# A change to a kernel

A Trainium2 kernel in raw Bass. Each change is traced through the code before it is run; then its result is given, and at the end why.

## The inputs

From the reference program:

~~~python
kernel_name = 'mk_metaformer_d1_conv_nchw256_r4_f57372'
_drawn_inputs = setup_inputs
def setup_inputs(seed: int=0):
    np.random.seed(seed)
    _w = jnp.asarray
    def _rec_inputs():
        import jax
        import jax.numpy as jnp
        _gk = jax.random.key(seed)
        x = -7.109e-05 + 0.9999 * jax.random.normal(jax.random.fold_in(_gk, 1), (16, 64, 32, 32), jnp.float32)
        return x
    x = _rec_inputs()
    def _L0_conv_setup():
        import jax, jax.numpy as jnp
        import numpy as np
        B, C, H, W_ = (16, 64, 32, 32)
        key = jax.random.key(seed)
        k1, k2 = jax.random.split(key)
        x = jax.random.normal(k1, (B, C, H, W_), dtype=jnp.float32)
        Wm = jax.random.normal(k2, (C, C), dtype=jnp.float32) * (1.0 / np.sqrt(C))
        b = jnp.zeros((C,), dtype=jnp.float32)
        return {'x': x, 'W': Wm, 'b': b}
    _L0_conv_all = _L0_conv_setup()
    _L0_conv_in = {k: v for k, v in _L0_conv_all.items() if k in ('W', 'b')}
    del _L0_conv_all
    def _L0_ffn_setup():
        import math
        import jax, jax.numpy as jnp
        import numpy as np
        CAPACITY_FACTOR = 1.25
        key = jax.random.key(seed)
        ks = jax.random.split(key, 5)
        B, L, D, F, E = (8, 2048, 64, 256, 8)
        h = jax.random.normal(ks[0], (B, L, D), dtype=jnp.float32)
        gate_w = jax.random.normal(ks[1], (D, E), dtype=jnp.float32) * 0.02
        gate_b = jnp.zeros((E,), dtype=jnp.float32)
        w1 = jax.random.normal(ks[2], (E, D, F), dtype=jnp.float32) * (1.0 / math.sqrt(D))
        b1 = jnp.zeros((E, F), dtype=jnp.float32)
        w2 = jax.random.normal(ks[3], (E, F, D), dtype=jnp.float32) * (1.0 / math.sqrt(F))
        b2 = jnp.zeros((E, D), dtype=jnp.float32)
        return {'h': h, 'gate_w': gate_w, 'gate_b': gate_b, 'w1': w1, 'b1': b1, 'w2': w2, 'b2': b2}
    _L0_ffn_all = _L0_ffn_setup()
    _L0_ffn_in = {k: v for k, v in _L0_ffn_all.items() if k in ('gate_w', 'gate_b', 'w1', 'b1', 'w2', 'b2')}
    del _L0_ffn_all
    return {'x': x, 'L0_conv_W': _L0_conv_in['W'], 'L0_conv_b': _L0_conv_in['b'], 'L0_ffn_gate_w': _L0_ffn_in['gate_w'], 'L0_ffn_gate_b': _L0_ffn_in['gate_b'], 'L0_ffn_w1': _L0_ffn_in['w1'], 'L0_ffn_b1': _L0_ffn_in['b1'], 'L0_ffn_w2': _L0_ffn_in['w2'], 'L0_ffn_b2': _L0_ffn_in['b2']}
def setup_inputs(seed=0):
    import zlib
    import numpy as np
    out = dict(_drawn_inputs(seed))
    spreads = {'L0_conv_b': (0.0, 0.529),
     'L0_ffn_gate_b': (0.0, 0.1),
     'L0_ffn_b1': (0.0, 0.8),
     'L0_ffn_b2': (0.0, 0.8)}
    factors = {}
    for name, (base, spread) in spreads.items():
        noise = np.random.default_rng([zlib.crc32(name.encode()), seed]).standard_normal(out[name].shape)
        drawn = base * np.exp(spread * noise) if base else spread * noise
        out[name] = jnp.asarray(drawn.astype(out[name].dtype))
    for name, factor in factors.items():
        out[name] = (out[name] * factor).astype(out[name].dtype)
    return out
~~~

## The kernel

This version passes the check below. Parts that the changes do not touch are left out, as marked.

~~~python
import concourse.bass as bass
from concourse import mybir
from contextlib import ExitStack
NB, C, HW = 16, 64, 1024
P = 128
NG = NB // 2
TT = HW // P
S = 2 * TT
E, F = 8, 256
NTOK = NB * HW
CAP = -(-NTOK * 5 // (4 * E))
SLOTS = E * CAP
ROW = C + 2
ST = CAP // P
UT = 4
NU = ST // UT
YG = 8
SIDE = 32
LAG = 6
RING = 12
class Group:
    def __init__(self, loop, offset):
        self.g = 2 * loop + offset
        self.u = offset % 2
        self.half = loop + offset // 2
class Turn:
    def __init__(self, loop, offset, front=True, back=True, ahead=True):
        self.i = 2 * loop + offset
        self.front = Group(loop, offset) if front else None
        self.back = Group(loop, offset - 1) if back else None
        self.ahead = Group(loop, offset + 1) if ahead else None
UNITS = [(0, 0, UT // 2), (0, UT // 2, UT // 2)] + [(e, UT * j, UT) for j in range(NU) for e in range(E)][1:]
def loads_of(n):
    return sum(UNITS[m][0] == UNITS[n][0] for m in range(n + 1))
def build(nc, x, conv_w, conv_b, gate_w, gate_b, w1, b1, w2, b2, const, dft, out):
    fp32, bf16, u32, i32 = mybir.dt.float32, mybir.dt.bfloat16, mybir.dt.uint32, mybir.dt.int32
    ALU, ACT, AX = mybir.AluOpType, mybir.ActivationFunctionType, mybir.AxisListType
    slot_rows = nc.dram_tensor("slot_rows", (SLOTS, ROW), fp32, kind="Internal").ap()
    token_out = nc.dram_tensor("token_out", (NTOK, C), fp32, kind="Internal").ap()
    x_rows = x.rearrange("b c h w -> (b c) (h w)")
    out_rows = out.rearrange("b c h w -> (b c) (h w)")
    with ExitStack() as ctx:
        def sb(name, shape, dt=fp32):
            return ctx.enter_context(nc.sbuf_tensor(name, shape, dt))
        def ps(name, shape):
            return ctx.enter_context(nc.psum_tensor(name, shape, fp32))
        def sem(name):
            return ctx.enter_context(nc.semaphore(name))
        kc = sb("kc", [P, const.shape[1]])
        at = 0
        views = []
        for width in (P, P, P, P, 2 * P, 4, P, P, S):
            views.append(kc[:, at:at + width])
            at += width
        ident, centre, before, ones, dft_rows, own_q, scan_keep, e_less_8, token_of = views
        dft_cols = sb("dft_cols", [4 * S, 2, C])
# ... lines 57 to 71 left out
        warm = sb("warm", [P, 4 * P], bf16)
        x_all = sb("x_all", [P, E, ST, C])
        x_cells = x_all[:].rearrange("p e s c -> p (e s c)")
        meta_all = sb("meta_all", [P, E, ST, 2])
        empty_row = x_cells[:, E * ST * C - ST * ROW:].rearrange("p (s c) -> p s c", c=ROW)
        zero_row = sb("zero_row", [P, S, C])
        x_in = [sb(f"x_in{i}", [P, HW]) for i in range(2)]
        x_tiles = [x_cells[:, at:at + HW].rearrange("p (t c) -> p t c", t=TT) for at in (4 * HW, 5 * HW)]
        sq1 = sb("sq1", [P, S, C])
        xn = sb("xn", [P, S, C])
# ... lines 82 to 99 left out
        col = sb("col", [C, NB])
        ys_all = sb("ys_all", [P, RING, UT, C])
        cf_diag = ys_all[0:C, 0:4, :, :].rearrange("p b i c -> p (b i) c")
        cf_all = sb("cf_all", [P, NG, 2 * C])
# ... lines 104 to 115 left out
        expo = sb("expo", [P, 2, E, TT])
        den = sb("den", [P, S])
        pick = sb("pick", [P, S])
        hot = sb("hot", [P, 2, E, TT])
        run = sb("run", [P, 2, E, TT], bf16)
        counts_held = sb("counts_held", [P, E], i32)
        carry = sb("carry", [P, E])
        start = sb("start", [P, 2, E])
        place = sb("place", [P, 2, E, TT])
        own = sb("own", [P, 2, E, TT])
        rank = sb("rank", [P, S])
        slot_f = sb("slot_f", [P, S])
        over = sb("over", [P, S])
        token_f = sb("token_f", [P, S])
        token_i = sb("token_i", [P, S], i32)
        rows = [sb(f"rows{i}", [P, S, ROW]) for i in range(2)]
        slots = [sb(f"slots{i}", [P, S], u32) for i in range(2)]
        xT = [sb(f"xT{i}", [P, 2 * P]) for i in range(2)]
        hid = [sb(f"hid{i}", [P, 2, 2, 2 * P]) for i in range(2)]
        yT = [sb(f"yT{i}", [P, 2 * P]) for i in range(2)]
        bad = sb("bad", [P, UT, C])
        neg = sb("neg", [P, UT, C])
        pos = sb("pos", [P, UT, C])
        edge = sb("edge", [P, UT, C])
        edge_free = sb("edge_free", [P, 1])
        pool_mark = sb("pool_mark", [P, 1])
        ys = [ys_all[:, b, :, :] for b in range(RING)]
        def flat(tile):
            return tile[:].rearrange("p s c -> p (s c)")[:, 0:HW]
        y_in = [x_in[0][:], x_in[1][:], flat(rows[0]), flat(rows[1])] + [x_cells[:, at:at + HW]
                                                                         for at in range(0, 4 * HW, HW)]
        o_sb = [flat(mix), flat(sq2), flat(x1), flat(xn), flat(sq1), flat(zero_row), x_cells[:, 6 * HW:7 * HW], x1T[:]]
        psX = ps("psX", [P, HW])
        psC = ps("psC", [P, HW])
        psD = ps("psD", [P, HW])
        psT = ps("psT", [P, 512])
        psM = ps("psM", [P, 512])
# ... lines 153 to 172 left out
        setup_done = sem("setup_done")
        empty_set = sem("empty_set")
        slot_init = sem("slot_init")
        token_init = sem("token_init")
# ... lines 177 to 214 left out
        numbered = sem("numbered")
# ... lines 216 to 218 left out
        rows_done = sem("rows_done")
        slots_done = sem("slots_done")
        rows_out = [sem(f"rows_out{i}") for i in range(2)]
        dve_step = sem("dve_step")
        slot_loaded = [sem(f"slot_loaded{i}") for i in range(E)]
# ... lines 224 to 230 left out
        counts_ready = sem("counts_ready")
        y_free = sem("y_free")
        y_done = sem("y_done")
        y_out = [sem(f"y_out{i}") for i in range(RING)]
        y_loaded = [sem(f"y_loaded{i}") for i in range(YG)]
        out_turned = sem("out_turned")
        out_added = sem("out_added")
        stored = [sem(f"stored{i}") for i in range(YG)]
        N_CONST = 2 * 16
        N_WEIGHTS = 8 * 16
        N_SETUP = 4
        FIRST_STEPS = 8
        TURN_STEPS = 25
        LAST_STEPS = 18
        SET_STEPS = 4
        A_STEPS = SET_STEPS + FIRST_STEPS + (NG - 1) * TURN_STEPS - 1 + LAST_STEPS
        PIX_STEPS = 10
        def centred(G):
            return 1 if isinstance(G.g, int) and G.g == 0 else G.g + 2
        def turned(G):
            return 2 if isinstance(G.g, int) and G.g == 0 else G.g + 3
        TURNED, UP, DOWN, BACK = (1, 4, 7, 9, 9), (2, 6, 9), (3, 8), (5, 9)
        def step_of(eager, ahead, n):
            if isinstance(n, int) and n < len(eager):
                return eager[n]
            return n + ahead
        def slots_turned(n):
            return step_of(TURNED, 5, n)
        def hid_made(n):
            return step_of(UP, 7, n)
        def y_made(n):
            return step_of(DOWN, 8, n)
        def y_turned(n):
            return step_of(BACK, 9, n)
        def wait_past(engine, semaphore, value):
            if not isinstance(value, int) or value > 0:
                engine.wait_ge(semaphore, value)
        def each_turn(engine, body):
            body(Turn(0, 0, back=False))
            body(Turn(0, 1))
            body(Turn(0, 2))
            with engine.Fori(1, NG // 2 - 1) as k:
                for o in range(2):
                    body(Turn(k, 1 + o))
            body(Turn(0, NG - 1, ahead=False))
            body(Turn(0, NG, front=False, ahead=False))
        def each_out(engine, body):
            for b in range(YG):
                body(b, 0, b)
        block = ctx.enter_context(nc.Block())
        @block.sync
        def _(sp):
            sp.dma_start(x_in[0][:], x_rows[0:P, :]).then_inc(x_loaded[0], 16)
            sp.dma_start(kc[:, 2 * P:], const[:, 2 * P:]).then_inc(const_in, 16)
            sp.dma_start(dft_cols[:], dft.rearrange("k (a n) -> k a n", a=2)).then_inc(const_in, 16)
            sp.dma_start(gb8[:], gate_b.partition_broadcast(P)).then_inc(weights_in, 16)
            sp.dma_start(cw[:], conv_w).then_inc(weights_in, 16)
            sp.dma_start(cb[:], conv_b.rearrange("(a n) -> a n", a=1)).then_inc(weights_in, 16)
            sp.dma_start(b_rows[0:2 * E, :], b1.rearrange("e (h f) -> (e h) f", h=2)).then_inc(weights_in, 16)
            for a in range(2):
                sp.dma_start(b_rows[2 * E:, a * C:(a + 1) * C], b2).then_inc(weights_in, 16)
            sp.wait_ge(gw_zero, 1)
            for h in range(2):
                sp.dma_start(gw[h * C:(h + 1) * C, h * E:(h + 1) * E], gate_w).then_inc(weights_in, 16)
            sp.dma_start(x_in[1][:], x_rows[P:2 * P, :]).then_inc(x_loaded[1], 16)
            sp.wait_ge(empty_set, 2)
            for e in range(E):
                sp.dma_start(slot_rows[e * CAP:(e + 1) * CAP, :].rearrange("(p j) c -> p j c", p=P),
                             empty_row).then_inc(slot_init, 16)
            def load_x(k, u):
                if isinstance(k, int) and k == 0 and u == 0:
                    sp.wait_ge(x_ready, turned(Group(0, 0)))
                else:
                    sp.wait_ge(x_sorted, 2 * k + u)
                sp.dma_start(x_in[u][:], x_rows[bass.ds((2 * k + u + 2) * P, P), :]).then_inc(x_loaded[u], 16)
            for u in range(2):
                load_x(0, u)
            for g in range(NG):
                sp.dma_start(token_out[g * S * P:(g + 1) * S * P, :].rearrange("(p j) c -> p j c", p=P),
                             zero_row[:]).then_inc(token_init, 16)
            with sp.Fori(1, NG // 2 - 1) as k:
                for u in range(2):
                    load_x(k, u)
            for a in range(2):
                sp.dma_start(w1_all[a * C:(a + 1) * C, :, :], w1.rearrange("e d f -> d e f")).then_inc(w_loaded, 16)
            sp.dma_start(w2_all[:].rearrange("f e h c -> f (e h) c"),
                         w2.rearrange("e (h f) c -> f (e h) c", h=2)).then_inc(w_loaded, 16)
            for u in range(2):
                sp.wait_ge(rows_out[u], NG // 2 * S * 16)
            def load_slots(n):
                e, at, tiles = UNITS[n]
                here = slot_rows[e * CAP + at * P:e * CAP + (at + tiles) * P, :].rearrange("(i p) c -> p i c", p=P)
                sp.dma_start(x_all[:, e, at:at + tiles, :], here[:, :, 0:C]).then_inc(slot_loaded[e], 16)
                sp.dma_start(meta_all[:, e, at:at + tiles, :], here[:, :, C:]).then_inc(meta_loaded[e], 16)
            for n, (e, at, tiles) in enumerate(UNITS):
                wait_past(sp, slot_loaded[e], 16 * (loads_of(n) - 1))
                wait_past(sp, meta_loaded[e], 16 * (loads_of(n) - 1))
                load_slots(n)
            def load_y(g, u):
                sp.dma_start(y_in[u], token_out[bass.ds(g * S * P, S * P), :]
                             .rearrange("(p j) c -> p (j c)", p=P)).then_inc(y_loaded[u], 16)
            sp.wait_ge(y_free, len(UNITS))
            for b in range(YG // 2):
                load_y(b, b)
            sp.wait_ge(step_mm, slots_turned(len(UNITS) - 1))
            for b in range(YG // 2, YG):
                load_y(b, b)
            for b in range(YG):
                sp.wait_ge(stored[b], NG // YG * 16)
        @block.gpsimd
        def _(pool):
            nc.gpsimd.iota(token_i[:], pattern=[[1, S]], base=0, channel_multiplier=S).then_inc(token_counted, 1)
            pool.wait_ge(const_in, N_CONST)
            pool.wait_ge(centre_in, 16)
            pool.wait_ge(cf_col_done, 1)
            nc.gpsimd.tensor_tensor(cf_diag[:, 2:NB, :], cf_col[:, 2:NB].unsqueeze(2).to_broadcast([C, NB - 2, C]),
                                    ident[0:C, 0:C].unsqueeze(1).to_broadcast([C, NB - 2, C]),
                                    ALU.mult).then_inc(diag_rest, 1)
            pool.wait_ge(slot_init, E * 16)
            def start(work):
                pool.sem_inc(work, 1)
            last_slot = pool.alloc_register("last_slot")
            pool.reg_mov(last_slot, SLOTS - 1)
            last_token = pool.alloc_register("last_token")
            pool.reg_mov(last_token, NTOK - 1)
            def dispatch(T):
                G = T.back
                if G is None:
                    return
                pool.wait_ge(slots_done, G.g + 1)
                pool.wait_ge(rows_done, G.g + 1)
                pool.wait_ge(numbered, G.g + 1)
                start(dispatching)
                for s in range(S):
                    pool.indirect_dma_start(
                        out=slot_rows, out_offset=bass.IndirectOffsetOnAxis(ap=slots[G.u][:, s:s + 1], axis=0),
                        in_=rows[G.u][:, s, :], in_offset=None,
                        bounds_check=last_slot, oob_is_err=False).then_inc(rows_out[G.u], 16)
            for g in range(NG):
                dispatch(Turn(0, g + 1))
            nc.gpsimd.memset(pool_mark[:], 0.0).then_inc(all_sent, 1)
            pool.wait_ge(token_init, NG * 16)
            pool.wait_ge(counts_ready, 1)
            held = [pool.value_load(counts_held[0:1, e:e + 1], min_val=0, max_val=NTOK) for e in range(E)]
            sent = [pool.alloc_register(f"sent{b}") for b in range(RING)]
            for b in range(RING):
                pool.reg_mov(sent[b], 0)
            def landed(n):
                b = n % RING
                pool.wait_ge(y_out[b], sent[b])
                pool.sem_inc(y_free, 1)
            def send(n):
                e, at, count = UNITS[n]
                b = n % RING
                ids = meta_all[:, e, at:at + count, :].bitcast(u32)
                def scatter(tiles):
                    pool.wait_ge(y_done, n + 1)
                    start(scattering)
                    for i in tiles:
                        pool.indirect_dma_start(
                            out=token_out, out_offset=bass.IndirectOffsetOnAxis(ap=ids[:, i, 1:2], axis=0),
                            in_=ys[b][:, i, :], in_offset=None,
                            bounds_check=last_token, oob_is_err=False).then_inc(y_out[b], 16)
                    pool.reg_add(sent[b], sent[b], 16 * len(tiles))
                for tiles in ((0, 1), (2, 3))[:count // 2]:
                    if n < RING and tiles[0] == 0:
                        scatter(tiles)
                    else:
                        with pool.If(held[e] > P * (at + tiles[0])):
                            scatter(tiles)
                if n >= LAG:
                    landed(n - LAG)
            for n in range(len(UNITS)):
                send(n)
            for n in range(len(UNITS) - LAG, len(UNITS)):
                landed(n)
        @block.scalar
        def _(act):
# ... lines 409 to 412 left out
            def square_ahead(G):
                act.wait_ge(x_ready, centred(G))
                wait_past(act, squares_summed[0], G.g)
                nc.scalar.activation(sq1[:].rearrange("p s c -> p (s c)"), psC[:], ACT.Square).then_inc(squared1, 1)
            def rough_root(G, norm):
                act.wait_ge(squares_summed[norm], G.g + 1)
                nc.scalar.activation(logvar[norm][:], squares[norm][:], ACT.Ln, bias=eps[norm][:, 0:1],
                                     scale=1.0 / C).then_inc(log_done[norm], 1)
                act.wait_ge(log_done[norm], G.g + 1)
                nc.scalar.activation(root[norm][:], logvar[norm][:], ACT.Exp, scale=-0.5).then_inc(root_done[norm], 1)
            def sort_x(G):
                act.wait_ge(x_loaded[G.u], 16 * (G.half + 1))
                if not (isinstance(G.g, int) and G.g < 3):
                    act.wait_ge(x_ready, G.g + 1)
                nc.scalar.copy(x_tiles[G.u], x_in[G.u][:].rearrange("q (p t) -> q t p", t=TT)).then_inc(x_sorted, 1)
# ... lines 428 to 479 left out
            def take_turned(n):
                (e, at, tiles), w = UNITS[n], n % 2
                act.wait_ge(step_mm, slots_turned(n))
                nc.scalar.copy(xT[w][:, 0:tiles // 2 * P], (psT, psM)[w][:, 0:tiles // 2 * P]).then_inc(xT_done, 1)
            def relu(n):
                (e, at, tiles), w = UNITS[n], n % 2
                act.wait_ge(step_mm, hid_made(n))
                for half in range(2):
                    last = nc.scalar.activation(
                        hid[w][:, half, :, 0:tiles // 2 * P],
                        (psX, psC)[w][:].rearrange("p (a h n) -> p h a n", a=2, h=2)[:, half, :, 0:tiles // 2 * P],
                        ACT.Relu, bias=b_cols[:, 2 * e + half:2 * e + half + 1])
                last.then_inc(hid_done, 1)
            def take_y(n):
                (e, at, tiles), w = UNITS[n], n % 2
                act.wait_ge(step_mm, y_made(n))
                nc.scalar.activation(yT[w][:, 0:tiles // 2 * P], psD[:, 512 * w:512 * w + tiles // 2 * P], ACT.Identity,
                                     bias=b_cols[:, 2 * E + e:2 * E + e + 1]).then_inc(yT_done, 1)
# ... lines 498 to 513 left out
            def store(g, k, b):
                act.wait_ge(out_added, g + 1)
                act.dma_start(out_rows[bass.ds(g * P, P), :], o_sb[b]).then_inc(stored[b], 16)
            each_out(act, store)
        @block.vector
        def _(dve):
            nc.vector.memset(warm[:], 0.0).then_inc(warm_set, 1)
            nc.vector.memset(gw[:], 0.0).then_inc(gw_zero, 1)
            for norm, value in enumerate((1e-6, 1e-5)):
                nc.vector.memset(eps[norm][:], value).then_inc(eps_set, 1)
            nc.vector.memset(zero_row[:], 0.0).then_inc(empty_set, 1)
            nc.vector.memset(empty_row, 1.0).then_inc(empty_set, 1)
            nc.vector.memset(carry[:], 0.0).then_inc(dve_step, 1)
            dve.wait_ge(pix_in, 16)
            nc.vector.tensor_reduce(pix_sum[:, 0:1], pix[:], AX.X, ALU.add).then_inc(pix_step, 1)
            dve.wait_ge(pix_step, 1)
            nc.vector.tensor_scalar(pix_sum[:, 1:2], pix_sum[:, 0:1], 1.0 / C, None, ALU.mult).then_inc(pix_step, 1)
            dve.wait_ge(pix_step, 2)
            nc.vector.tensor_scalar(pix[:], pix[:], pix_sum[:, 1:2], None, ALU.subtract).then_inc(pix_step, 1)
            dve.wait_ge(pix_step, 3)
            nc.vector.tensor_tensor(pix_sq[:], pix[:], pix[:], ALU.mult).then_inc(pix_step, 1)
            dve.wait_ge(pix_step, 4)
            nc.vector.tensor_reduce(pix_sum[:, 2:3], pix_sq[:], AX.X, ALU.add).then_inc(pix_step, 1)
            dve.wait_ge(pix_step, 5)
            nc.vector.tensor_scalar(pix_sum[:, 3:4], pix_sum[:, 2:3], 1.0 / C, 1e-6, ALU.mult,
                                    ALU.add).then_inc(pix_step, 1)
            dve.wait_ge(pix_rooted, 1)
            nc.vector.tensor_tensor(pix_root[:, 2:3], pix_root[:, 1:2], pix_root[:, 1:2], ALU.mult).then_inc(pix_step, 1)
            dve.wait_ge(pix_step, 7)
            nc.vector.scalar_tensor_tensor(pix_root[:, 2:3], pix_root[:, 2:3], -0.5, pix_sum[:, 3:4], ALU.mult,
                                           ALU.mult).then_inc(pix_step, 1)
            dve.wait_ge(pix_step, 8)
            nc.vector.scalar_tensor_tensor(pix_root[:, 3:4], pix_root[:, 2:3], 1.5, pix_root[:, 1:2], ALU.add,
                                           ALU.mult).then_inc(pix_step, 1)
            dve.wait_ge(pix_step, 9)
            nc.vector.tensor_scalar(pix_sq[:], pix[:], pix_root[:, 3:4], None, ALU.mult).then_inc(pix_step, 1)
            dve.wait_ge(weights_in, N_WEIGHTS)
            nc.vector.tensor_copy(gb[:], gb8[:].unsqueeze(1).unsqueeze(3)
# ... lines 552 to 560 left out
            class Steps:
                def __init__(self, base):
                    self.base, self.n = base, 0
                def done(self, instruction):
                    instruction.then_inc(dve_step, 1)
                    self.n += 1
                    return self.n
                def wait(self, n):
                    dve.wait_ge(dve_step, self.base + n)
            def sum_squares(st, i, norm, eps_value):
                nc.vector.tensor_reduce(squares[norm][:], (sq1, sq2)[norm][:], AX.X, ALU.add).then_inc(
                    squares_summed[norm], 1)
                dve.wait_ge(squares_summed[norm], i + 1)
                return st.done(nc.vector.tensor_scalar(variance[norm][:], squares[norm][:], 1.0 / C, eps_value,
                                                       ALU.mult, ALU.add))
            def sum_centred():
                nc.vector.tensor_reduce(mean_c[:], psC[:].rearrange("p (s c) -> p s c", c=C), AX.X,
                                        ALU.add).then_inc(mean_summed, 1)
            def newton_step(st, i, norm):
                y, q = root[norm][:], newton[norm][:]
                dve.wait_ge(root_done[norm], i + 1)
                st.wait(st.done(nc.vector.tensor_tensor(q, y, y, ALU.mult)))
                st.wait(st.done(nc.vector.scalar_tensor_tensor(q, q, -0.5, variance[norm][:], ALU.mult, ALU.mult)))
                st.wait(st.done(nc.vector.scalar_tensor_tensor(rstd[norm][:], q, 1.5, y, ALU.add, ALU.mult)))
            def over_c(tile):
                return tile.unsqueeze(2).to_broadcast([P, S, C])
            def thc(tile):
                return tile.rearrange("p (t h) c -> p t h c", h=2)
            def ht_e(tile):
                return tile[:].rearrange("p h e t -> p h t e")
            def th(tile):
                return tile[:].rearrange("p (t h) -> p h t", h=2)
            def over_e(tile):
                return th(tile).unsqueeze(2).to_broadcast([P, 2, E, TT])
            def a_turn(T):
                if isinstance(T.i, int) and T.i == 0:
                    st = Steps(SET_STEPS)
                else:
                    st = Steps(SET_STEPS + FIRST_STEPS + TURN_STEPS * (T.i - 1) - (0 if T.front else 1))
                i = T.i
                u = T.back.u if T.back else None
                def normalise():
                    newton_step(st, i, 0)
                    dve.wait_ge(mean_summed, i + 1)
                    nc.vector.tensor_tensor(mean_n[:], mean_c[:], rstd[0][:], ALU.mult).then_inc(mean_done, 1)
                    dve.wait_ge(mean_done, i + 1)
                    nc.vector.tensor_tensor(mean_q[:], mean_n[:].unsqueeze(1).to_broadcast([P, 4, S]),
                                            own_q.unsqueeze(2).to_broadcast([P, 4, S]),
                                            ALU.mult).then_inc(mean_split, 1)
                    nc.vector.tensor_tensor(xn[:], psC[:].rearrange("p (s c) -> p s c", c=C), over_c(rstd[0][:]),
                                            ALU.mult).then_inc(xn_done, 1)
                def root_back():
                    dve.wait_ge(squared2, i)
                    sum_squares(st, i - 1, 1, 1e-5)
                    newton_step(st, i - 1, 1)
                def choose():
                    dve.wait_ge(logits_mm, i)
                    nc.vector.tensor_tensor(
                        lg[:].rearrange("p h e t -> p t h e"), p_log.rearrange("p (t h e) -> p t h e", t=TT, h=2),
                        rstd[1][:].rearrange("p (t h) -> p t h", h=2).unsqueeze(3).to_broadcast([P, TT, 2, E]),
                        ALU.mult).then_inc(logits_read, 1)
                    dve.wait_ge(logits_read, i)
                    st.wait(st.done(nc.vector.tensor_tensor(lgb[:], lg[:], gb[:], ALU.add)))
                    st.wait(st.done(nc.vector.tensor_reduce(th(top), ht_e(lgb), AX.X, ALU.max)))
                    nc.vector.tensor_tensor(below[:], lgb[:], over_e(top), ALU.subtract).then_inc(below_done, 1)
                def gate():
                    dve.wait_ge(cf_exp_done, 1)
                    st.wait(st.done(nc.vector.tensor_scalar(cf_den[:], cf_exp[:], 1.0, None, ALU.add)))
                    nc.vector.reciprocal(cf_col[:], cf_den[:]).then_inc(cf_col_done, 1)
                    dve.wait_ge(cf_col_done, 1)
                    nc.vector.tensor_tensor(cf_diag[:, 0:2, :], cf_col[:, 0:2].unsqueeze(2).to_broadcast([C, 2, C]),
                                            ident[0:C, 0:C].unsqueeze(1).to_broadcast([C, 2, C]),
                                            ALU.mult).then_inc(diag_done, 1)
                def number():
                    dve.wait_ge(below_done, i)
                    st.wait(st.done(nc.vector.scalar_tensor_tensor(
                        cand[:].rearrange("p h e t -> p (h e t)"), below[:].rearrange("p h e t -> p (h e t)"), 0.0,
                        e_less_8, ALU.is_equal, ALU.mult)))
                    st.wait(st.done(nc.vector.tensor_reduce(th(pick), ht_e(cand), AX.X, ALU.min)))
                    st.wait(st.done(nc.vector.tensor_tensor(hot[:], cand[:], over_e(pick), ALU.is_equal)))
                    nc.vector.tensor_tensor_scan(run[:].rearrange("p h e t -> p (h e t)"), scan_keep,
                                                 hot[:].rearrange("p h e t -> p (h e t)"), 0.0,
                                                 ALU.mult, ALU.add).then_inc(run_done, 1)
                def fill_rows():
                    wait_past(dve, rows_out[u], T.back.half * S * 16)
                    nc.vector.tensor_tensor(rows[u][:, :, 0:C], psD[:].rearrange("p (s c) -> p s c", c=C),
                                            over_c(rstd[1][:]), ALU.mult).then_inc(rows_done, 1)
                    nc.vector.tensor_copy(rows[u][:].bitcast(u32)[:, :, C + 1], token_f[:]).then_inc(numbered, 1)
                    dve.wait_ge(numbered, i)
                    st.done(nc.vector.tensor_scalar(token_f[:], token_f[:], float(S * P), None, ALU.add))
                    dve.wait_ge(exp_done, i)
                    st.wait(st.done(nc.vector.tensor_reduce(th(den), ht_e(expo), AX.X, ALU.add)))
                    st.done(nc.vector.reciprocal(rows[u][:, :, C], den[:]))
                def mix_in():
                    dve.wait_ge(sf_mm, i + 1)
                    nc.vector.tensor_tensor(
                        sf_all[:], p_sf.rearrange("p (h q t) -> p h q t", h=2, q=4),
                        own_q.unsqueeze(1).unsqueeze(3).to_broadcast([P, 2, 4, TT]), ALU.mult).then_inc(sf_read, 1)
                    dve.wait_ge(sf_read, i + 1)
                    st.wait(st.done(nc.vector.tensor_reduce(th(sf), sf_all[:].rearrange("p h q t -> p h t q"),
                                                            AX.X, ALU.add)))
                    dve.wait_ge(cf_kept, 1 if isinstance(i, int) and i == 0 else 2)
                    st.wait(st.done(nc.vector.tensor_tensor(
                        thc(mix[:]),
                        cf_all[:, bass.ds(i, 1), :].rearrange("p a (h c) -> p a h c", h=2).to_broadcast([P, TT, 2, C]),
                        thc(over_c(sf[:])), ALU.add)))
                    dve.wait_ge(xn_done, i + 1)
                    st.wait(st.done(nc.vector.tensor_tensor(mix[:], mix[:], xn[:], ALU.mult)))
                def add_x():
                    dve.wait_ge(x_ready, turned(T.front))
                    wait_past(dve, x1_turned, i)
                    nc.vector.tensor_tensor(x1[:], mix[:], psX[:].rearrange("p (s c) -> p s c", c=C),
                                            ALU.add).then_inc(x1_done, 1)
                def square_next():
                    dve.wait_ge(squared1, i + 2)
                    sum_squares(st, i + 1, 0, 1e-6)
                    sum_centred()
                def place_rows():
                    dve.wait_ge(base_mm, i)
                    st.wait(st.done(nc.vector.tensor_tensor(
                        start[:], p_base.rearrange("p (h e) -> p h e", h=2),
                        carry[:].unsqueeze(1).to_broadcast([P, 2, E]), ALU.add)))
                    nc.vector.tensor_tensor(carry[:], carry[:], p_sum, ALU.add).then_inc(base_read, 1)
                    st.wait(st.done(nc.vector.tensor_tensor(
                        place[:], run[:], start[:].unsqueeze(3).to_broadcast([P, 2, E, TT]), ALU.add)))
                    st.wait(st.done(nc.vector.tensor_tensor(own[:], place[:], hot[:], ALU.mult)))
                    st.wait(st.done(nc.vector.tensor_reduce(th(rank), ht_e(own), AX.X, ALU.add)))
                    st.done(nc.vector.scalar_tensor_tensor(slot_f[:], pick[:], float(CAP), rank[:], ALU.mult, ALU.add))
                    st.wait(st.done(nc.vector.tensor_scalar(over[:], rank[:], float(CAP), float(1 << 20),
                                                            ALU.is_gt, ALU.mult)))
                    nc.vector.scalar_tensor_tensor(slots[u][:], slot_f[:], float(E * CAP - 1), over[:], ALU.add,
                                                   ALU.add).then_inc(slots_done, 1)
                if T.front:
                    normalise()
                if T.back:
                    root_back()
                if T.front and not T.back:
                    gate()
                if T.back:
                    choose()
                    number()
                    fill_rows()
                    place_rows()
                if T.front:
# ... lines 705 to 707 left out
                if T.ahead:
                    square_next()
                assert st.n == (FIRST_STEPS if not T.back else LAST_STEPS if not T.front else
                                TURN_STEPS if T.ahead else TURN_STEPS - 1)
            st = Steps(SET_STEPS - 1)
            dve.wait_ge(squared1, 1)
            last = sum_squares(st, 0, 0, 1e-6)
            sum_centred()
            st.wait(last)
            each_turn(dve, a_turn)
            nc.vector.tensor_copy(counts_held[:], carry[:]).then_inc(counts_ready, 1)
            def scaled(n, st):
                (e, at, count), w, b = UNITS[n], n % 2, n % RING
                tiles = slice(at, at + count)
                wait_past(dve, y_free, n - RING + 1)
                dve.wait_ge(step_mm, y_turned(n))
                dve.wait_ge(meta_loaded[e], 16 * loads_of(n))
                nc.vector.tensor_tensor(
                    ys[b][:, 0:count, :],
                    psD[:, 512 * w + 2 * P:512 * w + 2 * P + count * C].rearrange("p (i c) -> p i c", c=C),
                    meta_all[:, e, tiles, 0:1].to_broadcast([P, count, C]), ALU.mult).then_inc(y_read, 1)
                dve.wait_ge(y_read, n + 1)
            def guard(n, st):
                y, tiles = ys[n % RING][:, 0:UNITS[n][2], :], slice(0, UNITS[n][2])
                nc.vector.tensor_scalar(bad[:, tiles, :], y, 0.0, 0.0, ALU.mult, ALU.not_equal)
                nc.vector.tensor_scalar(neg[:, tiles, :], y, 0.0, -1e4, ALU.is_lt, ALU.mult)
                st.wait(st.done(nc.vector.tensor_scalar(pos[:, tiles, :], y, 0.0, 1e4, ALU.is_gt, ALU.mult)))
                st.wait(st.done(nc.vector.tensor_tensor(edge[:, tiles, :], neg[:, tiles, :], pos[:, tiles, :], ALU.add)))
            def replace(n):
                flat, tiles = "p i c -> p (i c)", slice(0, UNITS[n][2])
                nc.vector.copy_predicated(ys[n % RING][:, tiles, :].rearrange(flat),
                                          bad[:, tiles, :].bitcast(u32).rearrange(flat),
                                          edge[:, tiles, :].rearrange(flat)).then_inc(y_done, 1)
            for n in range(len(UNITS)):
                st = Steps(A_STEPS + 2 * n)
                scaled(n, st)
                guard(n, st)
                nc.vector.memset(edge_free[:], 0.0)
                replace(n)
            dve.wait_ge(x1_kept, NG)
            def add_output(g, k, b):
                dve.wait_ge(out_turned, g + 1)
                wait_past(dve, stored[b], k * 16)
                nc.vector.tensor_tensor(
                    o_sb[b].rearrange("q (p t) -> q p t", t=TT),
                    (psX, psC)[b % 2][:].rearrange("q (t p) -> q p t", t=TT),
                    x1T_all[:, bass.ds(g, 1), :].rearrange("q a (p t) -> q (a p) t", t=TT),
                    ALU.add).then_inc(out_added, 1)
            each_out(dve, add_output)
        @block.tensor
        def _(pe):
            def pixels(G):
                if isinstance(G.g, int) and G.g == 0:
                    return x_in[G.u][:].rearrange("q (p t) -> q t p", t=TT)
                return x_tiles[G.u]
            def keep_busy(bank, times):
                for _ in range(times):
                    nc.tensor.matmul(bank[:, 0:4 * P], ident_b[:], ident_b[:].unsqueeze(1).to_broadcast([P, 4, P]),
                                     start=True, stop=True)
            def centre_ahead(G, half):
                if half == 0:
                    if isinstance(G.g, int) and G.g == 0:
                        pe.wait_ge(x_loaded[0], 16)
                    else:
                        pe.wait_ge(x_sorted, G.g)
                    wait_past(pe, xn_done, G.g)
                for t in range(half * TT // 2, (half + 1) * TT // 2):
                    last = nc.tensor.matmul(psC[:, t * P:(t + 1) * P], pixels(G)[:, t, :], centre,
                                            start=True, stop=True)
                return last
            def turn_x(G):
                wait_past(pe, x1_done, G.g)
                for t in range(TT):
                    last = nc.tensor.transpose(psX[:, t * P:(t + 1) * P], pixels(G)[:, t, :], ident)
                return last
            def a_turn(T):
                i = T.i
                opening = isinstance(i, int) and i == 0
                def sum_counts():
                    pe.wait_ge(run_done, i)
                    counts = run[:].rearrange("p h e t -> p (h e) t")[:, :, TT - 1]
                    nc.tensor.matmul(p_base[:, 0:E], before_b[:], counts[:, 0:E], start=True, stop=True)
                    nc.tensor.matmul(p_base[:, E:], before_b[:], counts[:, E:], start=True, stop=False)
                    nc.tensor.matmul(p_base[:, E:], ones_b[:], counts[:, 0:E], start=False, stop=True)
                    nc.tensor.matmul(p_sum, ones_b[:], counts[:, 0:E], start=True, stop=False)
                    nc.tensor.matmul(p_sum, ones_b[:], counts[:, E:], start=False, stop=True).then_inc(base_mm, 1)
                if T.front:
                    pe.wait_ge(mean_split, i + 1)
# ... lines 796 to 814 left out
                if isinstance(i, int) and i == 1:
                    pe.wait_ge(diag_rest, 1)
                    pe.wait_ge(x1_done, 1)
                    for at in (slice(2, NB // 2), slice(NB // 2, NB)):
                        last = nc.tensor.matmul(psX[:, at.start * C:at.stop * C], ones[0:C, :],
                                                cf_diag[:, at, :].rearrange("k b c -> k (b c)"), start=True, stop=True)
                    last.then_inc(cf_mm, 1)
                if T.back:
# ... lines 823 to 873 left out
            def turn(n):
                (e, at, tiles), w = UNITS[n], n % 2
                pe.wait_ge(slot_loaded[e], 16 * loads_of(n))
                wait_past(pe, xT_done, n - 1)
                for i in range(tiles // 2):
                    last = nc.tensor.transpose((psT, psM)[w][:, i * P:(i + 1) * P],
                                               x_all[:, e, at + 2 * i:at + 2 * i + 2, :].rearrange("p s c -> p (s c)"),
                                               ident)
                return last
# ... lines 883 to 896 left out
            def down(n):
                (e, at, tiles), w = UNITS[n], n % 2
                pe.wait_ge(hid_done, n + 1)
                wait_past(pe, y_read, n - 1)
                for half in range(2):
                    for a in range(2):
                        last = nc.tensor.matmul(psD[a * C:(a + 1) * C, 512 * w:512 * w + tiles // 2 * P],
                                                w2_all[:, e, half, :], hid[w][:, half, a, 0:tiles // 2 * P], start=(half == 0), stop=(half == 1))
                return last
            def back(n):
                (e, at, tiles), w = UNITS[n], n % 2
                pe.wait_ge(yT_done, n + 1)
                for i in range(tiles // 2):
                    to = 512 * w + 2 * P + i * P
                    last = nc.tensor.transpose(psD[:, to:to + P], yT[w][:, i * P:(i + 1) * P], ident)
                return last
# ... lines 913 to 927 left out
            for n in range(2, len(UNITS)):
# ... lines 929 to 934 left out
                down(n).then_inc(step_mm, 1)
            back(len(UNITS) - 1).then_inc(step_mm, 1)
            def turn_output(g, k, b):
                pe.wait_ge(y_loaded[b], 16 * (k + 1))
                wait_past(pe, out_added, g - 1)
                for t in range(TT):
                    last = nc.tensor.transpose((psX, psC)[b % 2][:, t * P:(t + 1) * P],
                                               y_in[b][:, t * P:(t + 1) * P], ident)
                last.then_inc(out_turned, 1)
            each_out(pe, turn_output)
_INS = ["x", "L0_conv_W", "L0_conv_b", "L0_ffn_gate_w", "L0_ffn_gate_b", "L0_ffn_w1", "L0_ffn_b1", "L0_ffn_w2",
# ... lines 946 to 952 left out
    before = (p[:, None] < p[None, :]).astype(float)
# ... lines 954 to 957 left out
    rows = np.stack([np.cos(angle), np.sin(angle)], 1) / C
# ... lines 959 to 971 left out
def kernel(**inputs):
# ... lines 973 to 979 left out
    for name, a in [(n, inputs[n]) for n in _INS] + [("const", const), ("dft", dft)]:
        a = _np.ascontiguousarray(a)
        arrays[f"in_{name}_dram"] = a
        args.append(nc.dram_tensor(f"in_{name}_dram", a.shape, _mybir.dt.from_np(a.dtype), kind="ExternalInput").ap())
    args.append(nc.dram_tensor("out_dram", (NB, C, 32, 32), _mybir.dt.float32, kind="ExternalOutput").ap())
# ... lines 985 to 988 left out
~~~

## The check

Each version is built for the chip and then run in the instruction-level simulator with its race detector on. The run must end, and the outputs must be finite and agree with the reference within bounds. A version can fail by a data race, a semaphore race, a deadlock, NaN or inf, wrong values, a read of memory that it has not written, or a refusal by the build. The simulator fills memory that was never written with NaN and refuses most reads of bytes that still belong to an earlier tile. The race detector takes semaphore waits and drains, with what follows from them, as order. Queue order serves between TensorE's matmuls and transposes, except in the row-tile case below; on another engine it does not order a compute instruction's write after an earlier compute instruction's read, whatever the distance. It also counts as data races, when nothing orders them, two engines on one PSUM bank and 32-partition quadrant, reads included; two matmuls from different row tiles of one tiling mode into one bank and quadrant; and two Pool instructions in which different Q7 cores both read or both write the same 16 partitions, the cores being counted from each operand's start partition. A wait on an engine's compute instruction covers its earlier compute instructions. Most reads of SBUF or PSUM bytes last written under another tensor's name are refused, padding included.

## Change 1, to the kernel above

~~~diff
--- before.py
+++ after.py
@@ -9,7 +9,6 @@
 E, F = 8, 256
 NTOK = NB * HW
 CAP = -(-NTOK * 5 // (4 * E))
-SLOTS = E * CAP
 ROW = C + 2
 ST = CAP // P
 UT = 4
@@ -35,8 +34,8 @@
 def build(nc, x, conv_w, conv_b, gate_w, gate_b, w1, b1, w2, b2, const, dft, out):
     fp32, bf16, u32, i32 = mybir.dt.float32, mybir.dt.bfloat16, mybir.dt.uint32, mybir.dt.int32
     ALU, ACT, AX = mybir.AluOpType, mybir.ActivationFunctionType, mybir.AxisListType
-    slot_rows = nc.dram_tensor("slot_rows", (SLOTS, ROW), fp32, kind="Internal").ap()
-    token_out = nc.dram_tensor("token_out", (NTOK, C), fp32, kind="Internal").ap()
+    slot_rows = nc.dram_tensor("slot_rows", (E * NTOK, ROW), fp32, kind="Internal").ap()
+    token_out = nc.dram_tensor("token_out", (NTOK + E * CAP, C), fp32, kind="Internal").ap()
     x_rows = x.rearrange("b c h w -> (b c) (h w)")
     out_rows = out.rearrange("b c h w -> (b c) (h w)")
     with ExitStack() as ctx:
@@ -125,7 +124,6 @@
         own = sb("own", [P, 2, E, TT])
         rank = sb("rank", [P, S])
         slot_f = sb("slot_f", [P, S])
-        over = sb("over", [P, S])
         token_f = sb("token_f", [P, S])
         token_i = sb("token_i", [P, S], i32)
         rows = [sb(f"rows{i}", [P, S, ROW]) for i in range(2)]
@@ -137,6 +135,7 @@
         neg = sb("neg", [P, UT, C])
         pos = sb("pos", [P, UT, C])
         edge = sb("edge", [P, UT, C])
+        empties = sb("empties", [P, UT])
         edge_free = sb("edge_free", [P, 1])
         pool_mark = sb("pool_mark", [P, 1])
         ys = [ys_all[:, b, :, :] for b in range(RING)]
@@ -240,8 +239,8 @@
         N_WEIGHTS = 8 * 16
         N_SETUP = 4
         FIRST_STEPS = 8
-        TURN_STEPS = 25
-        LAST_STEPS = 18
+        TURN_STEPS = 24
+        LAST_STEPS = 17
         SET_STEPS = 4
         A_STEPS = SET_STEPS + FIRST_STEPS + (NG - 1) * TURN_STEPS - 1 + LAST_STEPS
         PIX_STEPS = 10
@@ -293,9 +292,9 @@
             for h in range(2):
                 sp.dma_start(gw[h * C:(h + 1) * C, h * E:(h + 1) * E], gate_w).then_inc(weights_in, 16)
             sp.dma_start(x_in[1][:], x_rows[P:2 * P, :]).then_inc(x_loaded[1], 16)
-            sp.wait_ge(empty_set, 2)
+            sp.wait_ge(empty_set, 3)
             for e in range(E):
-                sp.dma_start(slot_rows[e * CAP:(e + 1) * CAP, :].rearrange("(p j) c -> p j c", p=P),
+                sp.dma_start(slot_rows[e * NTOK:e * NTOK + CAP, :].rearrange("(p j) c -> p j c", p=P),
                              empty_row).then_inc(slot_init, 16)
             def load_x(k, u):
                 if isinstance(k, int) and k == 0 and u == 0:
@@ -319,7 +318,7 @@
                 sp.wait_ge(rows_out[u], NG // 2 * S * 16)
             def load_slots(n):
                 e, at, tiles = UNITS[n]
-                here = slot_rows[e * CAP + at * P:e * CAP + (at + tiles) * P, :].rearrange("(i p) c -> p i c", p=P)
+                here = slot_rows[e * NTOK + at * P:e * NTOK + (at + tiles) * P, :].rearrange("(i p) c -> p i c", p=P)
                 sp.dma_start(x_all[:, e, at:at + tiles, :], here[:, :, 0:C]).then_inc(slot_loaded[e], 16)
                 sp.dma_start(meta_all[:, e, at:at + tiles, :], here[:, :, C:]).then_inc(meta_loaded[e], 16)
             for n, (e, at, tiles) in enumerate(UNITS):
@@ -340,6 +339,9 @@
         @block.gpsimd
         def _(pool):
             nc.gpsimd.iota(token_i[:], pattern=[[1, S]], base=0, channel_multiplier=S).then_inc(token_counted, 1)
+            pool.wait_ge(empty_set, 2)
+            nc.gpsimd.iota(empty_row[:, :, C + 1].bitcast(i32), pattern=[[1, ST]], base=NTOK,
+                           channel_multiplier=ST).then_inc(empty_set, 1)
             pool.wait_ge(const_in, N_CONST)
             pool.wait_ge(centre_in, 16)
             pool.wait_ge(cf_col_done, 1)
@@ -349,10 +351,6 @@
             pool.wait_ge(slot_init, E * 16)
             def start(work):
                 pool.sem_inc(work, 1)
-            last_slot = pool.alloc_register("last_slot")
-            pool.reg_mov(last_slot, SLOTS - 1)
-            last_token = pool.alloc_register("last_token")
-            pool.reg_mov(last_token, NTOK - 1)
             def dispatch(T):
                 G = T.back
                 if G is None:
@@ -364,8 +362,7 @@
                 for s in range(S):
                     pool.indirect_dma_start(
                         out=slot_rows, out_offset=bass.IndirectOffsetOnAxis(ap=slots[G.u][:, s:s + 1], axis=0),
-                        in_=rows[G.u][:, s, :], in_offset=None,
-                        bounds_check=last_slot, oob_is_err=False).then_inc(rows_out[G.u], 16)
+                        in_=rows[G.u][:, s, :], in_offset=None).then_inc(rows_out[G.u], 16)
             for g in range(NG):
                 dispatch(Turn(0, g + 1))
             nc.gpsimd.memset(pool_mark[:], 0.0).then_inc(all_sent, 1)
@@ -389,8 +386,7 @@
                     for i in tiles:
                         pool.indirect_dma_start(
                             out=token_out, out_offset=bass.IndirectOffsetOnAxis(ap=ids[:, i, 1:2], axis=0),
-                            in_=ys[b][:, i, :], in_offset=None,
-                            bounds_check=last_token, oob_is_err=False).then_inc(y_out[b], 16)
+                            in_=ys[b][:, i, :], in_offset=None).then_inc(y_out[b], 16)
                     pool.reg_add(sent[b], sent[b], 16 * len(tiles))
                 for tiles in ((0, 1), (2, 3))[:count // 2]:
                     if n < RING and tiles[0] == 0:
@@ -685,11 +681,10 @@
                         place[:], run[:], start[:].unsqueeze(3).to_broadcast([P, 2, E, TT]), ALU.add)))
                     st.wait(st.done(nc.vector.tensor_tensor(own[:], place[:], hot[:], ALU.mult)))
                     st.wait(st.done(nc.vector.tensor_reduce(th(rank), ht_e(own), AX.X, ALU.add)))
-                    st.done(nc.vector.scalar_tensor_tensor(slot_f[:], pick[:], float(CAP), rank[:], ALU.mult, ALU.add))
-                    st.wait(st.done(nc.vector.tensor_scalar(over[:], rank[:], float(CAP), float(1 << 20),
-                                                            ALU.is_gt, ALU.mult)))
-                    nc.vector.scalar_tensor_tensor(slots[u][:], slot_f[:], float(E * CAP - 1), over[:], ALU.add,
-                                                   ALU.add).then_inc(slots_done, 1)
+                    st.wait(st.done(nc.vector.scalar_tensor_tensor(slot_f[:], pick[:], float(NTOK), rank[:],
+                                                                   ALU.mult, ALU.add)))
+                    nc.vector.tensor_scalar(slots[u][:], slot_f[:], float(E * NTOK - 1), None,
+                                            ALU.add).then_inc(slots_done, 1)
                 if T.front:
                     normalise()
                 if T.back:
@@ -727,6 +722,12 @@
                     psD[:, 512 * w + 2 * P:512 * w + 2 * P + count * C].rearrange("p (i c) -> p i c", c=C),
                     meta_all[:, e, tiles, 0:1].to_broadcast([P, count, C]), ALU.mult).then_inc(y_read, 1)
                 dve.wait_ge(y_read, n + 1)
+            def own_rows(n, st):
+                e, at, count = UNITS[n]
+                ids, to = meta_all[:, e, at:at + count, 1], empties[:, 0:count]
+                st.wait(st.done(nc.vector.tensor_scalar(to, ids.bitcast(i32), float(NTOK), float(e * CAP),
+                                                        ALU.is_ge, ALU.mult)))
+                st.wait(st.done(nc.vector.tensor_tensor(ids.bitcast(u32), ids.bitcast(i32), to, ALU.add)))
             def guard(n, st):
                 y, tiles = ys[n % RING][:, 0:UNITS[n][2], :], slice(0, UNITS[n][2])
                 nc.vector.tensor_scalar(bad[:, tiles, :], y, 0.0, 0.0, ALU.mult, ALU.not_equal)
@@ -739,8 +740,9 @@
                                           bad[:, tiles, :].bitcast(u32).rearrange(flat),
                                           edge[:, tiles, :].rearrange(flat)).then_inc(y_done, 1)
             for n in range(len(UNITS)):
-                st = Steps(A_STEPS + 2 * n)
+                st = Steps(A_STEPS + 4 * n)
                 scaled(n, st)
+                own_rows(n, st)
                 guard(n, st)
                 nc.vector.memset(edge_free[:], 0.0)
                 replace(n)
~~~

### Trace

1. The diff, in order.
   - `SLOTS` goes. `slot_rows` becomes E*NTOK rows, `token_out` NTOK + E*CAP rows.
   - Tile `over` goes and `empties` [P, UT] arrives.
   - `TURN_STEPS` 25→24, `LAST_STEPS` 18→17.
   - SP waits `empty_set` 3 and initialises rows e*NTOK to e*NTOK+CAP.
   - `load_slots` reads at e*NTOK.
   - Pool gains a wait on `empty_set` 2 and an iota into column C+1 of `empty_row`, incrementing `empty_set`.
   - Both bounds registers and both `bounds_check` arguments go.
   - `place_rows` makes `slot_f` with factor NTOK, and `slots` with one `tensor_scalar`.
   - `own_rows` adds two Vector instructions per unit; `Steps` stride 2→4.

2. Sizes. NTOK = 16384, CAP = 16384*5/32 = 2560, ST = 20, ROW = 66, NU = 5. `slot_rows` has 131072 rows and `token_out` 16384+20480 = 36864. SBUF loses 64 bytes per partition for `over` and gains 16 for `empties`, so space does not tighten.

3. `empty_set`. The Vector queue increments it on `memset(zero_row...)` and `memset(empty_row, 1.0)`, giving 2. Pool waits for 2, then its iota adds the third. Can the wait for 2 be met by the iota? No: the iota follows that wait. SP's wait for 3 needs all three, so the DMAs out of `empty_row` and `zero_row` follow every write. The iota rewrites bytes of the second memset, and Pool's wait orders that pair.

4. Could the new wait close a cycle? The two memsets precede the Vector queue's `wait_ge(pix_in, 16)` and have no printed wait ahead of them. Pool's first iota needs nothing. SP reaches its wait after issuing the constant loads and after `gw_zero`, an earlier Vector memset. Pool waits for `const_in` only after the iota. No edge points back.

5. Bytes of `empty_row`. It occupies cells 8920 to 10239 of `x_cells`. `x_tiles` ends at 6144 and the highest `o_sb` piece at 7168. Nothing printed overlaps it before the slot loads, and those come after `rows_out`, which follows Pool's `wait_ge(slot_init, E * 16)`. The name of the underlying tensor stays `x_all`. The two Pool iotas both start at partition 0, write different tensors, and each core keeps its own partitions.

6. Iota values. Partition p, slot s gets 16384 + 20p + s. The DMA view `(p j) c` puts it at row e*NTOK + 20p + s, so the id is NTOK plus the slot's index: 16384 at p=0,s=0 and 18943 at p=127,s=19. Output [P, 20] matches `pattern=[[1, ST]]`. The `.bitcast(i32)` keeps four-byte elements at step 66; element alignment holds. GpSimd writes SBUF here, which is allowed.

7. Slot arithmetic. `cand` is `e_less_8` where the maximum stands, whose contents are partly left out (constants); its name and the old `E*CAP - 1` offset agree on pick = e-8. New slot: (e-8)*16384 + rank + 131071 = e*16384 + rank - 1. For e=0, rank=1 it is 0; for e=7, rank=16384 it is 131071, the last row. Ranks start at 1 and never exceed NTOK, so every index is in bounds without the check. All values are below 2^24, so the fp32 arithmetic is exact, as the Trainium skill's VectorE page states.

8. Overflowing tokens. Rank 2561 for e=0 goes to row 2560, outside rows 0..2559 that `load_slots` reads. Could a different expert's region be hit? The region is 16384 rows wide, so no. Those tokens keep zeros from `token_init`, the old effect of `over`. Rows past CAP are uninitialised but never read: the last unit reads at=16, tiles=4, rows 2048..2559. Ranks within an expert are unique, so dispatch writes do not meet.

9. Step counts. Last turn: `root_back` 1+3, `choose` 2, `number` 3, `fill_rows` 3, `place_rows` 5 (start, place, own, rank, slot_f), total 17. Agreement with the assert. A full turn loses the same one, hence 24. `A_STEPS` uses both constants. The removed `over` also carried the wait that covered `slot_f`; `slot_f` now has its own `st.wait(st.done(...))` before `slots` reads it. The next write of `slot_f` comes after waits on later Vector instructions, which cover the old read. `slots[u]` is still guarded by `wait_past(dve, rows_out[u], ...)` in `fill_rows`.

10. `own_rows`, unit 0: e=0, at=0, count=2. `scaled` has waited for `meta_loaded[0]` ≥ 16, so the ids are present. Step 1 writes `empties[:, 0:2]` and is waited for; step 2 rewrites the ids in place and is waited for. A middle unit, e=3: ids ≥16384 get +7680. Last, e=7, at=16: the largest is 18943+17920 = 36863, the last row of `token_out`. Real ids are at most 16383 and get +0. Each slot range occurs once in `UNITS`, so nothing is shifted twice. Immediates are fp32 and the integer inputs convert exactly.

11. Is the in-place write ordered with the scatter's offset read? Pool waits `y_done` ≥ n+1, incremented by `replace(n)`, a later Vector instruction than `own_rows(n)`, whose two instructions were already waited for. The next load for the same expert writes different tiles of `meta_all`. `scaled` reads column 0 only. Reuse of `empties` by unit n+1 follows the wait on unit n's second step. Steps: 2 in `own_rows` plus 2 in `guard` is 4, matching `A_STEPS + 4 * n`.

12. Do scatters collide? Empty slots of expert e land at 16384 + 2560e + slot, unique across experts and units; without the shift, experts would share rows, and the shift removes that. Real rows are unique by token. Rows ≥16384 are never loaded by `load_y`, whose range ends at 8*2048 = 16384. Tiles skipped by `held[e]` were wholly empty, so nothing is lost.

13. Values in padding. Empty rows hold ones and a gate of 1.0, so the network gives finite rows. The id word is tiny but finite as fp32, the dtype in which the DMAs move it; `own_rows` and the scatter's offset read take it through integer views.

14. Nothing found breaks. Left-out lines could use `SLOTS` or `dve_step` elsewhere; the printed ones do not. The riskiest new access is the in-place id rewrite read by the Pool scatter, closed by `pool.wait_ge(y_done, n + 1)`; next is the strided same-size bitcast at build. The forecast is a pass.

Verdict before the run: it passes the check (chance of passing: 82 in 100).

### Result

The version passed the check. It also gave the right result on a Trainium2 chip.

## Why change 1 passed

A near version failed with a data race:

~~~text
RaceCondition: Single-core race (core 0)
WRITE(token_out) without proper synchronization with prior op WRITE(token_out) that updates y_out10 to 32, but this WRITE only waited on y_out10 >= 0. Both are SDMA packets (numbered per (queue, engine) ring, over the whole run, in the order their producers registered them): prior is packet #165 on SWDGE queue 0 (qPoolDynamic) engine 0; current is packet #183 on SWDGE queue 0 (qPoolDynamic) engine 0: same ring (engine 0), but no packet from #165 up to (not including) #183 carries DMB or WB, and a bit on the later packet itself orders nothing before it. Remedy: DMB or WB on the earlier packet ( [cut]
[cut]
~~~

From that version to this one:

~~~diff
--- before.py
+++ after.py
@@ -36,5 +36,5 @@
     ALU, ACT, AX = mybir.AluOpType, mybir.ActivationFunctionType, mybir.AxisListType
     slot_rows = nc.dram_tensor("slot_rows", (E * NTOK, ROW), fp32, kind="Internal").ap()
-    token_out = nc.dram_tensor("token_out", (NTOK + CAP, C), fp32, kind="Internal").ap()
+    token_out = nc.dram_tensor("token_out", (NTOK + E * CAP, C), fp32, kind="Internal").ap()
     x_rows = x.rearrange("b c h w -> (b c) (h w)")
     out_rows = out.rearrange("b c h w -> (b c) (h w)")
@@ -136,4 +136,5 @@
         pos = sb("pos", [P, UT, C])
         edge = sb("edge", [P, UT, C])
+        empties = sb("empties", [P, UT])
         edge_free = sb("edge_free", [P, 1])
         pool_mark = sb("pool_mark", [P, 1])
@@ -722,4 +723,10 @@
                     meta_all[:, e, tiles, 0:1].to_broadcast([P, count, C]), ALU.mult).then_inc(y_read, 1)
                 dve.wait_ge(y_read, n + 1)
+            def own_rows(n, st):
+                e, at, count = UNITS[n]
+                ids, to = meta_all[:, e, at:at + count, 1], empties[:, 0:count]
+                st.wait(st.done(nc.vector.tensor_scalar(to, ids.bitcast(i32), float(NTOK), float(e * CAP),
+                                                        ALU.is_ge, ALU.mult)))
+                st.wait(st.done(nc.vector.tensor_tensor(ids.bitcast(u32), ids.bitcast(i32), to, ALU.add)))
             def guard(n, st):
                 y, tiles = ys[n % RING][:, 0:UNITS[n][2], :], slice(0, UNITS[n][2])
@@ -734,6 +741,7 @@
                                           edge[:, tiles, :].rearrange(flat)).then_inc(y_done, 1)
             for n in range(len(UNITS)):
-                st = Steps(A_STEPS + 2 * n)
+                st = Steps(A_STEPS + 4 * n)
                 scaled(n, st)
+                own_rows(n, st)
                 guard(n, st)
                 nc.vector.memset(edge_free[:], 0.0)
~~~

The easiest break is two experts' empty slots scattering into one `token_out` row. With `bounds_check` removed, every empty row needs a real address, and the iota gives slot k the id 16384 + k for every expert alike.

The near version kept those ids and sized the tensor `NTOK + CAP`. Its message reports two unordered writes of `token_out`. The prior one updates `y_out10` to 32, so it is likely the second tile of unit 10 (e=1, at=4). The other is likely a later expert's scatter naming the same padding rows, from one of units 11 to 16 (e=2 to 7, at=4), which `send` issues before `landed(10)`; the message does not name the tiles. `send` waits for `y_out` only through `landed(n - LAG)`, so nearby units' scatters are unordered. The Trainium skill's DMA page says the same: DMAs on one engine and queue are not ordered, and only the completion semaphore orders them.

Here `own_rows` adds `e * CAP` to ids of at least NTOK, so expert e's slot k goes to 16384 + 2560e + k. The largest is 36863, the last of the 36864 rows from `NTOK + E * CAP`. Real ids, at most 16383, get +0. Both steps are waited for, and `pool.wait_ge(y_done, n + 1)` puts the offset read after the rewrite. No two scatters then need an order.

The trace in hindsight. The forecast was right. Step 12 decided it, with step 10 for the range: it named the shared rows and the shift that separates them, which is what the near run shows. The recounts hold: 17 steps in the last turn, 18943 and 36863 for the ids, 0 and 131071 for the slots, 8920 to 10239 for `empty_row`. Step 7 took `e_less_8` as e-8 from its name and the old offset, and step 9's full-turn count rests on partly left-out lines of `a_turn`; the pass bears both out. The pass also settles the doubt over the strided bitcast at build.

To carry over. When bounds-checked scatters are changed to send padding rows to real addresses, check that every padding row of every unordered scatter has its own destination, and that the rewritten indices are ordered before the scatter reads them.
